# A change to a kernel

A Trainium2 kernel in raw Bass. Each change is traced through the code before it is run; then its result is given, and at the end why.

## The inputs

From the reference program:

~~~python
kernel_name = 'mk_perceiver_d1_seqx_r4_b6d09a'
~~~

The reference program's inputs, by name, type and shape:

~~~text
x: float32 [1, 128, 512]
ctx_2048: float32 [1, 12544, 512]
L0_xattn_Wq: float32 [512, 2048]
L0_xattn_Wk: float32 [512, 2048]
L0_xattn_Wv: float32 [512, 2048]
L0_xattn_Wo: float32 [2048, 512]
L0_attn_log_decay: float32 [16]
L0_attn_Wq: float32 [512, 512]
L0_attn_Wk: float32 [512, 512]
L0_attn_Wv: float32 [512, 512]
L0_attn_Wo: float32 [512, 512]
L0_attn_Wg1: float32 [512, 32]
L0_attn_Wg2: float32 [32, 512]
L0_attn_norm_w: float32 [512]
L0_ffn_w1: float32 [2048, 512]
L0_ffn_b1: float32 [2048]
L0_ffn_ln_g: float32 [2048]
L0_ffn_ln_b: float32 [2048]
L0_ffn_w2: float32 [512, 2048]
L0_ffn_b2: float32 [512]
~~~

## The kernel

This version passes the check below. Parts that the changes do not touch are left out, as marked.

~~~python
from contextlib import ExitStack
import concourse.bass as bass
from concourse import mybir
P = 128
D = 512
KC = D // P
H = 16
HD = 128
SKV = 12544
CT = 2
CW = CT * P
NCH = SKV // CW
CHW = KC * CW + CT * D
PW = CHW // H
QW = 4 * PW
F = 2048
AH = 16
AHD = D // AH
WP = 16
EPS = 1e-5
NP = H // 2
WIN = 3
RING = 4
BLK = 2 * P
SLOT = 2 * 7 * BLK
LAG = 2
# ... lines 27 to 29 left out
EXP_SCALE = float(HD) ** -0.5 / (CTX_SCALE * Q_SCALE)
# ... lines 31 to 47 left out
STEPS = make_steps()
NS = len(STEPS)
def user(c, last):
    of = [k for k, (_, a, w) in enumerate(STEPS) if a <= c < a + w]
    return of[-1] if last else of[0]
# ... lines 53 to 59 left out
def window(k):
    _, a, w = STEPS[k]
# ... lines 62 to 67 left out
def block_in(k, slot):
    _, a, w = STEPS[k]
    return next(c for c in range(a, a + w) if ring_slot(c) == slot)
def perceiver_layer(nc, x_d, ctx_d, qk_d, vo_d, aw_d, wg1_d, wg2_d, w12_d, ld_d, normw_d, b1_d,
                    lng_d, lnb_d, b2_d, ident_d, diff_d, mask_d, out_d):
    es = ExitStack()
    with es:
# ... lines 75 to 78 left out
        def sem(name):
            return es.enter_context(nc.semaphore(name))
        tern_d = nc.dram_tensor("tern_d", [2 * WP, P, D], BF16, kind="Internal").ap()
        TRW = 7 * BLK * RING
        QSW = 7 * BLK
        bulk = sb("bulk", TRW + NP * QSW)
        nring = sb("nring", TRW)
        acc = sb("acc", H * D)
        stage = sb("stage", 8 * BLK)
        prob = sb("prob", 8 * WIN * P)
        pp = sb("pp", 2 * 7 * WIN * P, F16)
        pt = sb("pt", 2 * 2 * 7 * WIN * P, F16)
        part_e = sb("part_e", WIN * P)
        part_u = sb("part_u", WIN * P)
# ... lines 93 to 97 left out
        ld = sb("ld", AH)
        nmax = sb("nmax", 2 * H)
        lsum = sb("lsum", H)
        rsum = sb("rsum", H)
        alpha = sb("alpha", H)
        mx = sb("mx", 4)
        rl = sb("rl", 2)
        wabs = sb("wabs", 2 * WP)
        wsc = sb("wsc", 8)
        st = sb("st", 64)
        mhalf = sb("mhalf", AH)
# ... lines 109 to 122 stand in the diff
        xin0, y0 = (pt[:, n * 2 * D:(n + 1) * 2 * D].bitcast(F32) for n in range(2))
        decay = stage
        late = pp[:, :].bitcast(F32)
        diff, mask, g1t, wg1 = (late[:, n * P:(n + 1) * P] for n in range(4))
        wg2 = late[:, 4 * P:4 * P + D]
        ms = late[:, 8 * P:8 * P + 4 * AH]
        x2 = prob[:, 5 * D:6 * D]
        xt, qt = acc[:, 8 * D:9 * D], acc[:, 9 * D:9 * D + 2 * HD]
        def acc_of(h):
            at = (h + 4) % H * D
            return acc[:, at:at + D]
        def qk_slot(i):
            return (acc[:, 0:2 * D], wst[:, :], acc[:, 6 * D:8 * D])[i % 3]
        def q32(ii):
            return prob[:, 0:8 * BLK] if ii == 1 else acc[:, 2 * D:6 * D]
# ... lines 138 to 144 left out
        def h_rows_t(n):
            return prob[:, n * D // 2:(n + 1) * D // 2].bitcast(BF16)
# ... lines 147 to 157 left out
        def q_part(e, lo, blk=0, n=1):
            at = 2 * TRW + ((e * 2 + lo) * 7 + blk) * BLK
# ... lines 160 to 164 left out
        ps_t = pb("ps_t", 1024)
        ps_v = pb("ps_v", 1024)
        ps_w = pb("ps_w", 1024)
        ps_u, ps_a = ps_v[:, 0:D], ps_v[:, D:2 * D]
# ... lines 169 to 171 left out
        def h_turned(n):
            return (ps_t, ps_s)[n // 2][:, (n % 2) * D:(n % 2) * D + D // 2].bitcast(BF16)
        def cols(k):
            return STEPS[k][2] * P
# ... lines 176 to 178 left out
            return ps_s[:, D - cols(k):D]
        def bank_b(k):
            return ps_t[:, D - cols(k):D]
        def bank_d(k):
            return ps_t[:, D:D + cols(k)]
        def row_of(g):
            return (ps_w, ps_v)[g][:, D - BLK:D + BLK]
        def heads_of(k):
            return 2 * STEPS[k][0], 2 * STEPS[k][0] + 1
        def visit(k):
# ... lines 189 to 200 stand in the diff
        in_w = [sem(f"in_w{k}") for k in range(2)]
        out_w = [sem(f"out_w{k}") for k in range(2)]
        in_tern = sem("in_tern")
        in_aw = sem("in_aw")
        in_aw2 = [sem(f"in_aw2{n}") for n in range(3)]
        in_bc = sem("in_bc")
        half_set = sem("half_set")
        dve = sem("dve")
        lnx = sem("lnx")
        lna = sem("lna")
# ... lines 211 to 231 left out
        s4_done = sem("s4_done")
# ... lines 233 to 242 left out
        lo_done = sem("lo_done")
# ... lines 244 to 249 left out
        v4_done = sem("v4_done")
# ... lines 251 to 257 left out
        l_done = sem("l_done")
        acc_done = [sem(f"acc_done{g}") for g in range(2)]
# ... lines 260 to 264 left out
        dec_p = sem("dec_p")
        dec_e = sem("dec_e")
        dec_m = sem("dec_m")
# ... lines 268 to 270 left out
        ut_cp = sem("ut_cp")
        o_mm = sem("o_mm")
        o_cp = sem("o_cp")
        out_mm = sem("out_mm")
# ... lines 275 to 314 left out
        def prob_part(k, blk, n=1):
            return prob[:, (blk + 1) * cols(k):(blk + 1 + n) * cols(k)]
        def prob_of(k, g):
            return prob_part(k, (V21, V12)[g], 2)
        def scores_of(k, g):
            n = cols(k)
            return (ps_s, ps_t)[g][:, D - n:D + n]
        def nmax_of(k, g, before=0):
            at = (visit(k) - before) % 2 * H + heads_of(k)[g]
# ... lines 324 to 330 left out
        def _(sp):
            def load_qk(g):
                if g >= 3:
                    sp.wait_ge(qk_mm, g - 2)
                sp.dma_start(qk_slot(g), qk_d[Q_ORDER[g]]).then_inc(in_qk[g % 3], 16)
            def load_ctx(c):
                if c:
                    sp.wait_ge(ctx_lo, 3 * c)
                for n, blk in enumerate((B11, B12, B21, B22)):
                    sp.dma_start(stage[:, blk * BLK:(blk + 1) * BLK].rearrange("p (c n) -> p c n", c=2),
                                 ctx_d[4 * c + n // 2].rearrange("p (c h n) -> p c h n", c=2, h=2)[:, :, n % 2]).then_inc(in_ctx, 16)
            def turn_n(c):
                sp.wait_ge(ctx_lo, 3 * (c + 1))
                if c >= RING:
                    sp.wait_ge(v4_done, user(c - RING, True) + 1)
                sp.dma_start_transpose(whole_slot(nring16, c).rearrange("p (t q) -> p t q", q=P),
                                       whole_slot(bulk16, c)).then_inc(in_nt[c % 2], 16)
            def turn_p(k, g):
                sp.wait_ge(lo_done, 5 * k + (2, 5)[g])
                if k >= LAG:
                    sp.wait_ge(v4_done, k - 1)
                at, n = p_at(k, g), (8, 6)[g] * cols(k)
                to = pt_at(k) + at
                sp.dma_start_transpose(pt[:, to:to + n].rearrange("p (t q) -> p t q", q=P), pp[:, at:at + n]).then_inc(in_pt[g], 16)
            sp.dma_start(xin0, x_d).then_inc(in_x, 16)
            sp.dma_start(ident[:, :], ident_d).then_inc(in_x, 16)
# ... lines 357 to 361 left out
            load_ctx(1)
            load_qk(6)
            load_qk(7)
            def load_w(n):
                if n >= 2 * WP + 2:
                    sp.wait_ge(w_quant, n - 2 * WP - 1)
                elif n >= 2:
                    sp.wait_ge(w_abs, n - 1)
                sp.dma_start(wst[:, (n % 2) * D:(n % 2 + 1) * D], w12_d[n % (2 * WP)]).then_inc(in_w[n % 2], 16)
            def store_w(n):
# ... lines 372 to 380 stand in the diff
                turn_p(k - 1, 1)
                for c in range(1, NCH):
                    if SPLIT_AT[c] == k - 2:
                        turn_n(c)
# ... lines 385 to 393 stand in the diff
                if 0 <= k - QUANT_AT + 1 < 4 * WP and (k - QUANT_AT) % 2:
                    load_w(2 * WP + (k - QUANT_AT + 1) // 2)
                if 0 <= k - QUANT_AT - 1 < 4 * WP and (k - QUANT_AT) % 2:
                    store_w((k - QUANT_AT - 1) // 2)
                for c in range(2, NCH):
                    if SPLIT_AT[c] == k + 2:
                        load_ctx(c)
            sp.wait_ge(s4_done, NS)
            sp.wait_ge(in_pt[1], 16 * NS)
            sp.dma_start(diff[:, :], diff_d).then_inc(in_const, 16)
            sp.dma_start(mask[:, :], mask_d).then_inc(in_const, 16)
# ... lines 405 to 426 stand in the diff
            sp.dma_start(out_d, slot(15)).then_inc(stored, 16)
            sp.wait_ge(stored, 16)
        @block.gpsimd
        def _(pool):
            nc.gpsimd.memset(mhalf[:, :], -0.5).then_inc(half_set, 1)
            pool.wait_ge(half_set, 1)
            def rsqrt_guess(n, out, var, w):
                pool.wait_ge(lnx, n)
                nc.gpsimd.tensor_tensor(out, var, mhalf[:, 0:w], ALU.pow).then_inc(lna, 1)
            rsqrt_guess(1, st[:, 9:10], st[:, 8:9], 1)
# ... lines 437 to 449 left out
            def sums(k):
                if not visit(k):
                    return
                pool.wait_ge(al_done, alphas(k))
                h = heads_of(k)[0]
                total = lsum[:, h:h + 2]
                for b, op in ((alpha, ALU.mult), (rsum, ALU.add)):
                    nc.gpsimd.tensor_tensor(total, total, b[:, h:h + 2], op).then_inc(l_done, 1)
                    totals[0] += 1
                    pool.wait_ge(l_done, totals[0])
            sum_t(0)
            for k in range(NS):
# ... lines 462 to 466 left out
                if k == ABS_AT + 2 * WP + 1:
                    pool.wait_ge(w_sum, 1)
                    nc.gpsimd.partition_all_reduce(wsc[:, 2:4], wsc[:, 0:2], P, bass.bass_isa.ReduceOp.add).then_inc(w_all, 1)
            sums(NS - 1)
# ... lines 471 to 476 left out
        def _(act):
            act.wait_ge(ytp, 1)
            nc.scalar.activation(xt[:, :], ps_t[:, 0:D], ACT.Copy).then_inc(ytc, 1)
# ... lines 480 to 484 left out
            def q_out(ii):
# ... lines 486 to 488 left out
                nc.scalar.activation(q_piece(2 * ii), ps_u[:, :], ACT.Copy, scale=Q_SCALE).then_inc(q_even, 1)
            def q_hi_part(ii):
                act.wait_ge(q_sum, 4 * (ii + 1))
                nc.scalar.activation(q_part(STEPS[ii][0], 0, 0, 7), q_blocks(ii), ACT.Copy).then_inc(q_hi, 1)
# ... lines 493 to 500 left out
            def exp_head(k, g):
                h = heads_of(k)[g]
                act.wait_ge(nm_done[g], k + 1)
                if k:
                    act.wait_ge(lo_done, 5 * k)
                    act.wait_ge(p_sum, 4 * k)
                if visit(k) > 1:
                    act.wait_ge(l_done, 2 * alphas(k - NP))
# ... lines 509 to 519 left out
            def value_a(k):
                act.wait_ge(v1_done, k + 1)
                if k:
                    act.wait_ge(acc_done[0], k)
                nc.scalar.activation(val_b, val_a, ACT.Copy).then_inc(va_copied, 1)
            def value_e_u(k):
                act.wait_ge(v5_done, k + 1)
                act.wait_ge(d_done, min(k + 1 + LAG, NS))
                nc.scalar.activation(part_e[:, 0:BLK], val_e, ACT.Copy).then_inc(ve_copied, 1)
                act.wait_ge(v6_done, k + 1)
                if k:
                    act.wait_ge(ve_done, k)
                nc.scalar.activation(part_v[:, :], val_b, ACT.Copy).then_inc(vu_copied, 1)
            def step(k):
                ii = k + 2
                act.wait_ge(s1_done, k + 1)
                nc.scalar.activation(bank_b(k), bank_a(k), ACT.Copy).then_inc(a_copied, 1)
                act.wait_ge(s5_done, k + 1)
                if k > LAG:
                    act.wait_ge(vd_done, k - LAG)
                nc.scalar.activation(part_e[:, 0:cols(k)], bank_e(k), ACT.Copy).then_inc(e_copied, 1)
                act.wait_ge(s6_done, k + 1)
                nc.scalar.activation(part_u[:, 0:cols(k)], bank_b(k), ACT.Copy).then_inc(u_copied, 1)
                if ii < NP:
                    q_copy(ii)
                if 0 <= k - ABS_AT < 2 * WP:
                    n = k - ABS_AT
                    piece = wst[:, (n % 2) * D:(n % 2 + 1) * D]
                    act.wait_ge(in_w[n % 2], 16 * (n // 2 + 1))
                    nc.scalar.activation(piece, piece, ACT.Abs, accum_out=wabs[:, n:n + 1]).then_inc(w_abs, 1)
                if ii < NP:
                    q_out(ii)
                exp_head(k, 0)
                if k >= LAG:
                    value_a(k - LAG)
                exp_head(k, 1)
                if k >= LAG:
                    value_e_u(k - LAG)
                hi_part(k, V22, 3, 0)
                hi_part(k, S1, 1, 1)
                hi_part(k, S3, 1, 2)
                hi_part(k, S2, 1, 3)
                hi_part(k, S4, 1, 4)
                if visit(k):
                    for g, h in enumerate(heads_of(k)):
                        last = nc.scalar.activation(alpha[:, h:h + 1], nmax_of(k, g, 1), ACT.Exp, bias=nmax_of(k, g), scale=-1.0)
                    last.then_inc(al_done, 1)
                if ii < NP:
                    q_hi_part(ii)
                split_hi(k + 1)
            q_copy(0)
            q_out(0)
            split_hi(-1)
            q_copy(1)
            q_hi_part(0)
            q_out(1)
            q_hi_part(1)
            for k in range(NS):
                step(k)
            for f in range(H):
                act.wait_ge(ut_mm, f + 1)
                if f >= 2:
# ... lines 582 to 593 stand in the diff
            nc.scalar.activation(slot(1), ps_t[:, 0:D], ACT.Copy).then_inc(ytc, 1)
            act.wait_ge(p_mm, 1)
            nc.scalar.activation(g1t[0:AHD, :], ps_a[0:AHD, 0:P], ACT.Copy).then_inc(g1_cp, 1)
            for n, src in enumerate((ps_s[:, 0:D], ps_s[:, D:2 * D])):
                act.wait_ge(p_mm, n + 2)
                nc.scalar.activation(slot(3 + 2 * n), src, ACT.Silu).then_inc(a_silu, 1)
            act.wait_ge(p_mm, 4)
            nc.scalar.activation(slot(12), ps_b[:, :], ACT.Tanh, scale=0.5).then_inc(a_exp, 1)
            act.wait_ge(p_mm, 5)
            nc.scalar.activation(slot(7), ps_a[:, :], ACT.Silu).then_inc(a_silu, 1)
            nc.scalar.activation(rl[0:1, 0:1], mhalf[0:1, 0:1], ACT.Gelu)
            act.wait_ge(at_mm, 1)
            nc.scalar.activation(slot(1), ps_t[:, 0:D], ACT.Copy).then_inc(at_cp, 1)
# ... lines 607 to 609 left out
            nc.scalar.activation(prob[:, :].bitcast(BF16)[:, 0:D], ps_a[:, 0:D // 2].bitcast(BF16), ACT.Copy).then_inc(f_tc, 1)
# ... lines 611 to 628 left out
        def _(v):
            chain = [0]
            def link(ins):
                chain[0] += 1
                ins.then_inc(dve, 1)
                v.wait_ge(dve, chain[0])
            guesses = [0]
            def refine(r, var, tmp):
                guesses[0] += 1
                v.wait_ge(lna, guesses[0])
                if var.shape[1] == 1:
                    link(nc.vector.scalar_tensor_tensor(tmp, r, var, r, ALU.mult, ALU.mult))
                else:
                    link(nc.vector.tensor_tensor(tmp, r, r, ALU.mult))
                    link(nc.vector.tensor_tensor(tmp, tmp, var, ALU.mult))
                link(nc.vector.tensor_scalar(tmp, tmp, -0.5, 1.5, ALU.mult, ALU.add))
                link(nc.vector.tensor_tensor(r, r, tmp, ALU.mult))
            def layer_norm(src, dst):
                link(nc.vector.bn_stats(st[:, 0:6], src))
                link(nc.vector.bn_aggr(st[:, 6:8], st[:, 0:6]))
                nc.vector.tensor_scalar(st[:, 8:9], st[:, 7:8], EPS, None, ALU.add).then_inc(lnx, 1)
                refine(st[:, 9:10], st[:, 8:9], st[:, 10:11])
                nc.vector.tensor_scalar(dst, src, st[:, 6:7], st[:, 9:10], ALU.subtract, ALU.mult).then_inc(ydone, 1)
            v.wait_ge(in_x, 32)
            link(nc.vector.tensor_copy(identb[:, :], ident[:, :]))
            layer_norm(xin0, y0)
            def q_out(ii):
# ... lines 656 to 658 left out
                nc.vector.tensor_scalar(q_piece(2 * ii + 1), ps_a[:, :], Q_SCALE, None, ALU.mult).then_inc(q_odd, 1)
            def q_four_sums(ii):
# ... lines 661 to 664 left out
                nc.vector.tensor_tensor(s1, a21, a22, ALU.add).then_inc(q_sum, 1)
# ... lines 666 to 670 left out
            def q_lo_part(ii):
                v.wait_ge(q_hi, ii + 1)
                nc.vector.tensor_tensor(q_part(STEPS[ii][0], 1, 0, 7), q_blocks(ii), q_part(STEPS[ii][0], 0, 0, 7),
                                        ALU.subtract).then_inc(q_lo, 1)
            PIECES = ((0, 3), (3, 2), (5, 2))
            def split_lo(k, n):
# ... lines 677 to 681 left out
                nc.vector.scalar_tensor_tensor(t_part(c, 1)[:, at:at + m], stage[:, at:at + m], CTX_SCALE,
                                               t_part(c, 0)[:, at:at + m], ALU.mult, ALU.subtract).then_inc(ctx_lo, 1)
            maxima = [0]
            def add_and_max(k, g):
                dst, a, b, done = ((bank_e(k), bank_e(k), part_u, e_done), (bank_d(k), bank_b(k), part_e, d_done))[g]
# ... lines 687 to 693 left out
            def nm_head(k, g):
# ... lines 695 to 702 left out
                else:
                    nc.vector.tensor_scalar(nmax_of(k, g), whole, -EXP_SCALE, None, ALU.mult).then_inc(nm_done[g], 1)
            def prob_sum(k, n):
                dst, a, b, op = ((S1, V21, V22, ALU.add), (S3, V21, V11, ALU.subtract),
                                 (S2, S1, V11, ALU.subtract), (S4, S2, V12, ALU.subtract))[n]
                if n == 0:
                    v.wait_ge(exp_done[0], k + 1)
                    if k:
                        v.wait_ge(lo_done, 5 * k)
# ... lines 712 to 718 left out
            def lo_part(k, blk, n, place):
                v.wait_ge(hi_done, 5 * k + place)
                nc.vector.scalar_tensor_tensor(pp_part(k, 1, blk, n), prob_part(k, blk, n), P_SCALE, pp_part(k, 0, blk, n),
                                               ALU.mult, ALU.subtract).then_inc(lo_done, 1)
            def add_values(k, g):
                if k < 0:
                    return
                h = heads_of(k)[g]
                v.wait_ge((v4_done, ve_done)[g], k + 1)
                if visit(k):
                    nc.vector.scalar_tensor_tensor(acc_of(h), acc_of(h), alpha[:, h:h + 1], row_of(g), ALU.mult,
                                                   ALU.add).then_inc(acc_done[g], 1)
                else:
                    nc.vector.tensor_copy(acc_of(h), row_of(g)).then_inc(acc_done[g], 1)
            def value_sum_d(k):
                v.wait_ge(v7_done, k + 1)
                v.wait_ge(ve_copied, k + 1)
                if k:
                    v.wait_ge(acc_done[0], k)
                nc.vector.tensor_tensor(val_d, val_b, part_e[:, 0:BLK], ALU.subtract).then_inc(vd_done, 1)
            def value_sum_e(k):
                v.wait_ge(v3_done, k + 1)
                v.wait_ge(vu_copied, k + 1)
                nc.vector.tensor_tensor(val_e, part_v[:, :], val_e, ALU.subtract).then_inc(ve_done, 1)
            def quant(k, m):
                if not 0 <= k - QUANT_AT < 4 * WP or (k - QUANT_AT) % 2:
# ... lines 745 to 747 left out
                if m == 0:
                    v.wait_ge(in_w[n % 2], 16 * (WP + n // 2 + 1))
                    nc.vector.tensor_scalar(piece, piece, wsc[:, 4 + n // WP:5 + n // WP], MAGIC, ALU.mult, ALU.add).then_inc(w_step, 1)
                elif m == 1:
                    v.wait_ge(w_step, 2 * n + 1)
                    nc.vector.tensor_scalar(piece, piece, -MAGIC, 1.0, ALU.add, ALU.min).then_inc(w_step, 1)
# ... lines 754 to 758 left out
            def step(k):
# ... lines 760 to 770 left out
                v.wait_ge(s4_done, k + 1)
# ... lines 772 to 776 left out
                if k == ABS_AT + 2 * WP + 1:
                    v.wait_ge(w_abs, 2 * WP)
                    nc.vector.tensor_reduce(wsc[:, 0:2], wabs[:, :].rearrange("p (m n) -> p m n", m=2), AX.X,
                                            ALU.add).then_inc(w_sum, 1)
                if k == QUANT_AT - 1:
                    v.wait_ge(w_all, 1)
                    link(nc.vector.tensor_scalar(wsc[:, 6:8], wsc[:, 2:4], 1.0 / (F * D), 1e-5, ALU.mult, ALU.max))
                    link(nc.vector.reciprocal(wsc[:, 4:6], wsc[:, 6:8]))
# ... lines 785 to 791 left out
                if k >= LAG:
                    value_sum_d(k - LAG)
# ... lines 794 to 802 left out
                if k >= LAG:
                    value_sum_e(k - LAG)
                add_values(k - LAG, 1)
                add_values(k - LAG, 0)
                quant(k, 2)
            q_out(0)
            q_four_sums(0)
            for n in range(3):
                split_lo(-1, n)
            q_out(1)
# ... lines 813 to 827 stand in the diff
                    v.wait_ge(ut_mm, f - 1)
                nc.vector.tensor_scalar(un[:, (f % 2) * D:(f % 2 + 1) * D], acc_of(h), rl[:, f % 2:f % 2 + 1],
                                        1.0 / (P_SCALE * CTX_SCALE), ALU.mult, ALU.mult).then_inc(un_done, 1)
            def o_copy(f):
# ... lines 832 to 865 stand in the diff
            layer_norm(x1[:, :], slot(0))
            v.wait_ge(dec_m, 4)
            for j in range(4):
                v.wait_ge(sc_mm, j + 1)
                src = (ps_s[:, 0:D], ps_s[:, D:2 * D], ps_t[:, 0:D], ps_t[:, D:2 * D])[j]
                nc.vector.tensor_tensor(slot(8 + j), src, decay[:, j * D:(j + 1) * D], ALU.mult).then_inc(sc_dec, 1)
            v.wait_ge(a_exp, 1)
            v.wait_ge(ao_mm, 1)
            link(nc.vector.scalar_tensor_tensor(slot(13), slot(12), 1.0, ps_u[:, :], ALU.add, ALU.mult))
            link(nc.vector.tensor_tensor(slot(14), slot(13), slot(13), ALU.mult))
            link(nc.vector.tensor_reduce(ms[:, 0:AH], slot(14).rearrange("p (h e) -> p h e", h=AH), AX.X, ALU.add))
            nc.vector.tensor_scalar(ms[:, AH:2 * AH], ms[:, 0:AH], 0.25 / AHD, EPS, ALU.mult, ALU.add).then_inc(lnx, 1)
            v.wait_ge(in_bc, 16 * 5)
            nc.vector.scalar_tensor_tensor(slot(13), slot(13), 0.5, nwb, ALU.mult, ALU.mult)
            refine(ms[:, 2 * AH:3 * AH], ms[:, AH:2 * AH], ms[:, 0:AH])
            nc.vector.tensor_tensor(slot(14).rearrange("p (h e) -> p h e", h=AH),
                                    slot(13).rearrange("p (h e) -> p h e", h=AH),
                                    ms[:, 2 * AH:3 * AH].rearrange("p (h o) -> p h o", o=1).to_broadcast([P, AH, AHD]),
                                    ALU.mult).then_inc(an_done, 1)
            v.wait_ge(x2_done, 1)
            def row_factors(w, both):
                refine(st[:, 13:14], st[:, 12:13], st[:, 10:11])
                if both:
                    link(nc.vector.tensor_tensor(st[:, 14:15], st[:, 9:10], st[:, 13:14], ALU.mult))
                f = st[:, 14:15] if both else st[:, 13:14]
                link(nc.vector.tensor_scalar(st[:, 17:18], st[:, 17:18], f, 1e-5, ALU.mult, ALU.max))
                link(nc.vector.reciprocal(st[:, 18:19], st[:, 17:18]))
                link(nc.vector.tensor_scalar(st[:, 18:19], st[:, 18:19], 127.0, f, ALU.mult, ALU.mult))
            def to_8_bits(y, dst, ready):
                link(nc.vector.tensor_scalar(y, y, st[:, 18:19], MAGIC, ALU.mult, ALU.add))
                link(nc.vector.tensor_scalar(y, y, MAGIC + 127.0, MAGIC - 128.0, ALU.min, ALU.max))
                nc.vector.tensor_scalar(dst, y, -MAGIC, None, ALU.add).then_inc(ready, 1)
            def back_factor(w):
                link(nc.vector.tensor_scalar(st[:, 19:20], st[:, 17:18], 1.0 / 127.0, wsc[:, 6 + w:7 + w], ALU.mult,
                                             ALU.mult))
            y = slot(0)
            link(nc.vector.bn_stats(st[:, 0:6], x2[:, :]))
            link(nc.vector.bn_aggr(st[:, 6:8], st[:, 0:6]))
            nc.vector.tensor_scalar(st[:, 8:9], st[:, 7:8], EPS, None, ALU.add).then_inc(lnx, 1)
            link(nc.vector.tensor_scalar(y, x2[:, :], st[:, 6:7], None, ALU.subtract))
            refine(st[:, 9:10], st[:, 8:9], st[:, 10:11])
            link(nc.vector.scalar_tensor_tensor(st[:, 12:13], st[:, 9:10], st[:, 7:8], st[:, 9:10], ALU.mult, ALU.mult))
            nc.vector.tensor_scalar(st[:, 12:13], st[:, 12:13], EPS, None, ALU.add).then_inc(lnx, 1)
            link(nc.vector.tensor_reduce(st[:, 17:18], y, AX.X, ALU.max, apply_absolute_value=True))
# ... lines 910 to 912 left out
            def h_in(n):
                v.wait_ge(h_mm, n + 1)
                src = (ps_s[:, 0:D], ps_s[:, D:2 * D], ps_t[:, 0:D], ps_t[:, D:2 * D])[n]
                nc.vector.scalar_tensor_tensor(slot(n), src, st[:, 19:20], b1b[:, n * D:(n + 1) * D], ALU.mult,
                                               ALU.add).then_inc(h_done, 1)
            def h_silu_of(n):
                v.wait_ge(h_exp, n + 1)
                nc.vector.scalar_tensor_tensor(slot(8 + n), slot(8 + n), 1.0, slot(n), ALU.add,
                                               ALU.mult).then_inc(h_silu, 1)
            def h_stats(n):
                v.wait_ge(h_gelu, n + 1)
                link(nc.vector.bn_stats(st[:, 24 + 6 * n:30 + 6 * n], slot(4 + n)))
# ... lines 925 to 936 left out
            link(nc.vector.bn_aggr(st[:, 6:8], st[:, 24:48]))
            nc.vector.tensor_scalar(st[:, 8:9], st[:, 7:8], EPS, None, ALU.add).then_inc(lnx, 1)
            for n in range(4):
                last = nc.vector.scalar_tensor_tensor(slot(n), slot(4 + n), st[:, 6:7], lngb[:, n * D:(n + 1) * D],
                                                      ALU.subtract, ALU.mult)
            link(last)
            refine(st[:, 9:10], st[:, 8:9], st[:, 10:11])
            for n in range(4):
                nc.vector.scalar_tensor_tensor(slot(n), slot(n), st[:, 9:10], lnbb[:, n * D:(n + 1) * D], ALU.mult,
                                               ALU.add).then_inc(h_norm, 1)
# ... lines 947 to 949 left out
            link(nc.vector.tensor_reduce(st[:, 16:17], st[:, 20:24], AX.X, ALU.add))
            nc.vector.tensor_scalar(st[:, 12:13], st[:, 16:17], 1.0 / F, EPS, ALU.mult, ALU.add).then_inc(lnx, 1)
            v.wait_ge(h_norm, 4)
            link(nc.vector.tensor_reduce(st[:, 49:50], slot(2, 2), AX.X, ALU.max, apply_absolute_value=True))
            link(nc.vector.tensor_tensor(st[:, 17:18], st[:, 48:49], st[:, 49:50], ALU.max))
# ... lines 955 to 958 left out
            link(nc.vector.tensor_tensor(slot(14), x2[:, :], b2b, ALU.add))
            v.wait_ge(f2_mm, 1)
            nc.vector.scalar_tensor_tensor(slot(15), ps_c[:, :], st[:, 19:20], slot(14), ALU.mult,
                                           ALU.add).then_inc(res, 1)
        @block.tensor
        def _(pe):
            mm = nc.tensor.matmul
            def transposes(dst, src, n, idn):
                for k in range(n):
                    last = nc.tensor.transpose(dst[:, k * P:(k + 1) * P], src[:, k * P:(k + 1) * P], idn[:, :])
                return last
            pe.wait_ge(ydone, 1)
            transposes(ps_t, y0, KC, ident).then_inc(ytp, 1)
# ... lines 972 to 974 left out
            def q_heads(ii):
                if ii >= 5:
                    pe.wait_ge(acc_done[0], ii - 4)
                for i in (2 * ii, 2 * ii + 1):
                    w = qk_slot(i)
                    pe.wait_ge(in_qk[i % 3], 16 * (i // 3 + 1))
                    for c in range(KC):
                        last = mm(ps_c[:, BLK + (i % 2) * HD:BLK + (i % 2 + 1) * HD], w[:, c * HD:(c + 1) * HD], xt[:, c * P:(c + 1) * P],
                                  start=(c == 0), stop=(c == KC - 1), skip_group_check=True)
                last.then_inc(q_mm, 1)
            def q_prime(i):
# ... lines 986 to 989 left out
                if i >= 10:
                    pe.wait_ge(acc_done[1], i // 2 - 4)
                for c in range(KC):
                    last = mm((ps_u, ps_a)[i % 2][:, c * P:(c + 1) * P], w[:, D + c * P:D + (c + 1) * P],
                              qt[:, (i % 2) * HD:(i % 2 + 1) * HD], start=True, stop=True)
                last.then_inc(qk_mm, 1)
            def product(k, dst, a, b, first, last):
                e = STEPS[k][0]
                for c in range(2):
                    for qlo, tlo in ((0, 0), (0, 1), (1, 0)):
                        at = 0
                        for run in window(k)[1]:
                            n = run[2]
                            out = dst[:, at:at + n * P]
                            ins = mm(out if n == 1 else out.rearrange("p (n m) -> p n m", m=P),
                                     q_part(e, qlo, a)[:, c * P:(c + 1) * P], t_moving(k, run, tlo, b, c),
                                     start=(first and c == 0 and qlo == 0 and tlo == 0 and at == 0),
                                     stop=(last and c == 1 and qlo == 1 and at + n * P == cols(k)), skip_group_check=True)
                            at += n * P
                return ins
            def value_product(k, dst, a, b, first, last):
                w = STEPS[k][2]
                g = a // GROUP
                for n, slot in enumerate(window(k)[0]):
                    c = block_in(k, slot)
                    for plo, clo in ((0, 0), (0, 1), (1, 0)):
                        tile = pt_at(k) + p_at(k, g, plo, a % GROUP) + n * P
                        ins = mm(dst, pt[:, tile:tile + P], n_part(c, clo, b), start=(first and n == 0 and plo == 0 and clo == 0),
                                 stop=(last and n == w - 1 and plo == 1), skip_group_check=True)
                return ins
            def values(k):
                _, lowest, w = STEPS[k]
                pe.wait_ge(in_pt[0], 16 * (k + 1))
                for c in range(max(lowest, lowest + w - 2), lowest + w):
                    turned(pe, c)
                if k:
                    pe.wait_ge(acc_done[0], k)
                    pe.wait_ge(acc_done[1], k)
                if k + 4 < NP:
                    pe.wait_ge(q_even, k + 5)
                value_product(k, val_a, V11, B22, True, False).then_inc(v1_done, 1)
                if k + 4 < NP:
                    pe.wait_ge(q_odd, k + 5)
                value_product(k, val_e, S1, T3, True, False).then_inc(v5_done, 1)
                pe.wait_ge(in_pt[1], 16 * (k + 1))
                pe.wait_ge(va_copied, k + 1)
                value_product(k, val_b, S2, T2, False, False).then_inc(v6_done, 1)
                value_product(k, val_a, V12, B21, False, True)
                pe.wait_ge(vu_copied, k + 1)
                value_product(k, val_b, S3, T1, False, False).then_inc(v7_done, 1)
                pe.wait_ge(ve_copied, k + 1)
                value_product(k, val_e, S4, B11, False, True).then_inc(v3_done, 1)
                pe.wait_ge(vd_done, k + 1)
                value_product(k, val_b, V22, T4, False, True).then_inc(v4_done, 1)
            def step(k):
                _, a, w = STEPS[k]
                if k < NP:
                    pe.wait_ge(q_lo, k + 1)
                if k:
                    pe.wait_ge(exp_done[0], k)
                pe.wait_ge(ctx_lo, 3 * (a + w))
                ii = k + 2
                product(k, bank_a(k), A11, B11, True, False).then_inc(s1_done, 1)
                product(k, bank_e(k), S1, T1, True, False).then_inc(s5_done, 1)
                pe.wait_ge(a_copied, k + 1)
                product(k, bank_b(k), S2, T2, False, False).then_inc(s6_done, 1)
                product(k, bank_a(k), A12, B21, False, True).then_inc(s2_done, 1)
                if ii < NP:
                    q_heads(ii)
                pe.wait_ge(u_copied, k + 1)
                product(k, bank_b(k), S3, T3, False, False).then_inc(s7_done, 1)
                pe.wait_ge(e_copied, k + 1)
                product(k, bank_e(k), S4, B22, False, True).then_inc(s3_done, 1)
                if ii < NP:
                    q_prime(2 * ii)
                pe.wait_ge(d_done, k + 1)
                product(k, bank_b(k), A22, T4, False, True).then_inc(s4_done, 1)
                if ii < NP:
                    q_prime(2 * ii + 1)
                if k >= LAG:
                    values(k - LAG)
            for ii in range(2):
                q_heads(ii)
                q_prime(2 * ii)
                q_prime(2 * ii + 1)
            for k in range(NS):
                step(k)
            def turn(f):
                pe.wait_ge(un_done, f + 1)
                pe.wait_ge(exp_done[0], NS)
                if f >= 2:
# ... lines 1081 to 1088 stand in the diff
                    pe.wait_ge(o_cp, f - 1)
                for c in range(KC):
                    half = (c + 2) % KC
                    last = mm(ps_t[:, (f % 2) * D:(f % 2) * D + HD], w[:, half * HD:(half + 1) * HD],
# ... lines 1093 to 1114 stand in the diff
                    mm(ps_s[:, 0:D], identb[:, :], wter[:, 0:D], start=True, stop=True)
            keep_warm(14)
            pe.wait_ge(ydone, 2)
            transposes(ps_t, acc, KC, ident).then_inc(ytp, 1)
            pe.wait_ge(ytc, 2)
            yt = slot(1)
            for c in range(KC):
                last = mm(ps_a[0:AHD, 0:P], wg1[:, c * AHD:(c + 1) * AHD], yt[:, c * P:(c + 1) * P], start=(c == 0),
                          stop=(c == KC - 1))
            last.then_inc(p_mm, 1)
            for n, (w, s) in enumerate(((aw_q, in_aw), (aw_k, in_aw2[0]))):
                pe.wait_ge(s, 16)
                for e in range(KC):
                    for c in range(KC):
                        last = mm(ps_s[:, n * D + e * P:n * D + (e + 1) * P], w[:, c * D + e * P:c * D + (e + 1) * P],
                                  yt[:, c * P:(c + 1) * P], start=(c == 0), stop=(c == KC - 1))
                last.then_inc(p_mm, 1)
            pe.wait_ge(g1_cp, 1)
            mm(ps_b[:, :], g1t[0:AHD, :], wg2[0:AHD, :], start=True, stop=True).then_inc(p_mm, 1)
            pe.wait_ge(in_aw2[1], 16)
            for c in range(KC):
                last = mm(ps_a[:, :], yt[:, c * P:(c + 1) * P], aw_v[:, c * D:(c + 1) * D], start=(c == 0),
                          stop=(c == KC - 1))
            last.then_inc(p_mm, 1)
            pe.wait_ge(a_silu, 2)
            for j in range(4):
                dst = (ps_s, ps_s, ps_t, ps_t)[j]
                for e in range(4):
                    last = mm(dst[:, (j % 2) * D + e * P:(j % 2) * D + (e + 1) * P],
                              slot(5)[AHD * j:AHD * (j + 1), e * P:(e + 1) * P],
                              slot(3)[AHD * j:AHD * (j + 1), e * P:(e + 1) * P], start=True, stop=True)
                last.then_inc(sc_mm, 1)
            pe.wait_ge(a_silu, 3)
            for j in range(4):
                pe.wait_ge(sc_dec, j + 1)
                for e in range(4):
                    h = 4 * e + j
                    last = mm(ps_u[:, h * AHD:(h + 1) * AHD], slot(8 + j)[:, e * P:(e + 1) * P],
                              slot(7)[:, h * AHD:(h + 1) * AHD], start=True, stop=True)
            last.then_inc(ao_mm, 1)
            mm(ps_c[:, :], ident[:, :], x1[:, :], start=True, stop=False)
            keep_warm(16)
            pe.wait_ge(an_done, 1)
            transposes(ps_t, slot(14), KC, ident).then_inc(at_mm, 1)
            pe.wait_ge(at_cp, 1)
            pe.wait_ge(in_aw2[2], 16)
            for c in range(KC):
                last = mm(ps_c[:, :], slot(1)[:, c * P:(c + 1) * P], aw_o[:, c * D:(c + 1) * D], start=False,
                          stop=(c == KC - 1))
            last.then_inc(ap_mm, 1)
            def second(n):
                pe.wait_ge(f2_tc, n + 1)
                for k in range(4):
                    c = 4 * n + k
                    last = mm(ps_c[:, :], h_rows_t(n)[:, k * P:(k + 1) * P], tern[:, WP * D + c * D:WP * D + (c + 1) * D],
                              start=(c == 0), stop=(c == WP - 1), skip_group_check=True)
                return last
            keep_warm(28)
            pe.wait_ge(f_q, 1)
            transposes(ps_a[:, 0:D // 2].bitcast(BF16), slot(2)[:, 0:D // 2].bitcast(BF16), KC, identb).then_inc(f_tp, 1)
            pe.wait_ge(f_tc, 1)
            pe.wait_ge(in_tern, 32)
            rows_t = prob[:, :].bitcast(BF16)
            for n in range(4):
                for c in range(KC):
                    dst = (ps_s, ps_s, ps_t, ps_t)[n]
                    last = mm(dst[:, (n % 2) * D:(n % 2 + 1) * D], rows_t[:, c * P:(c + 1) * P],
                              tern[:, c * F + n * D:c * F + (n + 1) * D], start=(c == 0), stop=(c == KC - 1))
                last.then_inc(h_mm, 1)
# ... lines 1184 to 1191 left out
            last = second(3)
            last.then_inc(f2_mm, 1)
def kernel(x, ctx_2048, L0_xattn_Wq, L0_xattn_Wk, L0_xattn_Wv, L0_xattn_Wo, L0_attn_log_decay, L0_attn_Wq,
# ... lines 1195 to 1203 left out
    ctx_t = ctx.reshape(NCH, CW, KC, P).transpose(0, 3, 2, 1).reshape(NCH, P, KC * CW)
    ctx_n = ctx.transpose(0, 2, 1, 3).reshape(NCH, P, CT * D)
    packed = np.concatenate([ctx_t, ctx_n], axis=2).reshape(NCH, P, 4, QW).transpose(0, 2, 1, 3)
    def heads(w):
        return np.asarray(w).reshape(KC, P, H, HD).transpose(2, 1, 0, 3).reshape(H, P, KC * HD)
    wk_t = np.asarray(L0_xattn_Wk).T.reshape(H, HD, D)
# ... lines 1210 to 1242 left out
~~~

## The check

Each version is built for the chip and then run in the instruction-level simulator with its race detector on. The run must end, and the outputs must be finite and agree with the reference within bounds. A version can fail by a data race, a semaphore race, a deadlock, NaN or inf, wrong values, a read of memory that it has not written, or a refusal by the build. The simulator fills memory that was never written with NaN and refuses most reads of bytes that still belong to an earlier tile. The race detector takes semaphore waits and drains, with what follows from them, as order. Queue order serves between TensorE's matmuls and transposes, except in the row-tile case below; on another engine it does not order a compute instruction's write after an earlier compute instruction's read, whatever the distance. It also counts as data races, when nothing orders them, two engines on one PSUM bank and 32-partition quadrant, reads included; two matmuls from different row tiles of one tiling mode into one bank and quadrant; and two Pool instructions in which different Q7 cores both read or both write the same 16 partitions, the cores being counted from each operand's start partition. A wait on an engine's compute instruction covers its earlier compute instructions. Most reads of SBUF or PSUM bytes last written under another tensor's name are refused, padding included.

## Change 1, to the kernel above

~~~diff
--- before.py
+++ after.py
@@ -109,14 +109,12 @@
         bulk16 = bulk[:, :].bitcast(F16)
         nring16 = nring[:, :].bitcast(F16)
         SL = 2 * D
-        un, ut, ot = prob[:, 0:2 * D], prob[:, 2 * D:4 * D], prob[:, 4 * D:4 * D + 2 * P]
-        VO = TRW + 3 * QSW
-        AQ = VO + 4 * SL
+        un, ut, ot = prob[:, 2 * D:4 * D], prob[:, 4 * D:6 * D], part_u[:, 0:3 * P]
+        VO, NVO = TRW + 3 * QSW, 8
         tern = bulk[:, 0:WP * D].bitcast(BF16)
         b1b, lngb = (bulk[:, WP * D + n * F:WP * D + (n + 1) * F] for n in range(2))
-        ring_vo = bulk[:, VO:AQ]
-        lnbb = bulk[:, AQ:AQ + F]
-        aw_q = bulk[:, AQ + F:AQ + F + KC * D]
+        ring_vo = bulk[:, VO:VO + NVO * SL]
+        aw_q, lnbb = (pt[:, n * 2 * F:(n + 1) * 2 * F].bitcast(F32) for n in range(2))
         b2b, nwb = wst[:, 0:D], wst[:, D:2 * D]
         aw_k, aw_v, aw_o = (nring[:, n * KC * D:(n + 1) * KC * D] for n in range(3))
         xin, x1 = (nring[:, 3 * KC * D + n * D:3 * KC * D + (n + 1) * D] for n in range(2))
@@ -189,12 +187,16 @@
             return sum(e == STEPS[k][0] for e, _, _ in STEPS[:k])
         def alphas(k):
             return sum(visit(i) > 0 for i in range(k + 1))
+        def vo_slot(f):
+            return ring_vo[:, (f % NVO) * SL:(f % NVO + 1) * SL]
+        def last_step(e):
+            return max(k for k, step in enumerate(STEPS) if step[0] == e)
         Q_ORDER = [h for k in range(NP) for h in heads_of(k)]
         ABS_AT, QUANT_AT = 10, 50
         in_x = sem("in_x")
         in_const = sem("in_const")
         in_qk = [sem(f"in_qk{k}") for k in range(3)]
-        in_vo = [sem(f"in_vo{k}") for k in range(4)]
+        in_vo = [sem(f"in_vo{k}") for k in range(NVO)]
         in_ctx = sem("in_ctx")
         in_nt = [sem(f"in_nt{g}") for g in range(2)]
         in_pt = [sem(f"in_pt{g}") for g in range(2)]
@@ -372,9 +374,9 @@
                 sp.wait_ge(w_quant, n + 1)
                 sp.dma_start(tern_d[n], wter[:, (n % 2) * D:(n % 2 + 1) * D]).then_inc(out_w[n % 2], 16)
             def load_vo(f):
-                if f >= 4:
-                    sp.wait_ge(out_mm, f - 3)
-                sp.dma_start(ring_vo[:, (f % 4) * SL:(f % 4 + 1) * SL], vo_d[Q_ORDER[f]]).then_inc(in_vo[f % 4], 16)
+                if f >= NVO:
+                    sp.wait_ge(out_mm, f - NVO + 1)
+                sp.dma_start(vo_slot(f), vo_d[Q_ORDER[f]]).then_inc(in_vo[f % NVO], 16)
             turn_n(0)
             for k in range(1, NS + 1):
                 turn_p(k - 1, 0)
@@ -385,9 +387,13 @@
                 for g in (2 * k + 6, 2 * k + 7):
                     if g < H:
                         load_qk(g)
-                if k == NS - 2:
-                    sp.wait_ge(s4_done, max(i for i, step in enumerate(STEPS) if step[0] == 5) + 1)
-                    for f in range(4):
+                if k == last_step(5) + 1:
+                    sp.wait_ge(s4_done, last_step(5) + 1)
+                    for f in range(5):
+                        load_vo(f)
+                if k == last_step(7) + 1:
+                    sp.wait_ge(s4_done, last_step(7) + 1)
+                    for f in range(5, NVO):
                         load_vo(f)
                 if 0 <= k - ABS_AT + 1 < 2 * WP:
                     load_w(k - ABS_AT + 1)
@@ -405,22 +411,21 @@
             sp.dma_start(ld[:, :], ld_d.rearrange("(o n) -> o n", o=1).to_broadcast([P, AH])).then_inc(in_const, 16)
             sp.dma_start(wg1[:, :], wg1_d).then_inc(in_const, 16)
             sp.dma_start(wg2[0:AHD, :], wg2_d).then_inc(in_const, 16)
+            for f in range(NVO, NVO + 3):
+                load_vo(f)
+            sp.wait_ge(v4_done, NS)
             sp.dma_start(aw_q, aw_d[0]).then_inc(in_aw, 16)
-            load_vo(4)
-            sp.wait_ge(v4_done, NS)
-            for n, w in enumerate((aw_k, aw_v, aw_o)):
+            for n, w in enumerate((aw_k, aw_v)):
+                load_vo(NVO + 3 + n)
                 sp.dma_start(w, aw_d[n + 1]).then_inc(in_aw2[n], 16)
-                load_vo(5 + n)
             sp.dma_start(xin, x_d).then_inc(in_xr, 16)
-            load_vo(8)
+            for f in range(NVO + 5, H):
+                load_vo(f)
+            sp.dma_start(aw_o, aw_d[3]).then_inc(in_aw2[2], 16)
             for n in range(2):
                 sp.wait_ge(out_w[n], 16 * WP)
-            for f in range(9, H):
-                load_vo(f)
-                if f in (11, 13):
-                    n = (f - 11) // 2
-                    sp.dma_start(tern[:, n * WP * D:(n + 1) * WP * D].rearrange("p (n d) -> p n d", d=D),
-                                 tern_d[n * WP:(n + 1) * WP].rearrange("n p d -> p n d")).then_inc(in_tern, 16)
+                sp.dma_start(tern[:, n * WP * D:(n + 1) * WP * D].rearrange("p (n d) -> p n d", d=D),
+                             tern_d[n * WP:(n + 1) * WP].rearrange("n p d -> p n d")).then_inc(in_tern, 16)
             for dst, src, n in ((nwb, normw_d, D), (b1b, b1_d, F), (lngb, lng_d, F), (lnbb, lnb_d, F), (b2b, b2_d, D)):
                 sp.dma_start(dst, src.rearrange("(o n) -> o n", o=1).to_broadcast([P, n])).then_inc(in_bc, 16)
             sp.wait_ge(res, 1)
@@ -582,12 +587,10 @@
                     act.wait_ge(o_mm, f - 1)
                 nc.scalar.activation(ut[:, (f % 2) * D:(f % 2 + 1) * D], ps_s[:, (f % 2) * D:(f % 2 + 1) * D],
                                      ACT.Copy).then_inc(ut_cp, 1)
-                if f == 0:
-                    value_a(NS - 2)
-                    value_e_u(NS - 2)
-                    value_a(NS - 1)
-                    value_e_u(NS - 1)
-                if f == 6:
+                if f in (2, 3):
+                    value_a(NS - 4 + f)
+                    value_e_u(NS - 4 + f)
+                if f == 8:
                     act.wait_ge(dec_p, 4)
                     nc.scalar.activation(decay[:, :], decay[:, :], ACT.Exp).then_inc(dec_e, 1)
             act.wait_ge(ytp, 2)
@@ -813,15 +816,14 @@
             q_lo_part(0)
             q_four_sums(1)
             q_lo_part(1)
-            for k in range(NS):
+            for k in range(NS - 1):
                 step(k)
-            v.wait_ge(lo_done, 5 * NS)
             def norm_head(f):
                 h = Q_ORDER[f]
-                if f == 0:
-                    v.wait_ge(l_done, 2 * alphas(NS - 1))
+                final = last_step(h // 2)
+                v.wait_ge(l_done, 2 * alphas(final))
                 for g in range(2):
-                    v.wait_ge(acc_done[g], NS - LAG if f < 2 else NS)
+                    v.wait_ge(acc_done[g], final + 1)
                 nc.vector.reciprocal(rl[:, f % 2:f % 2 + 1], lsum[:, h:h + 1]).then_inc(rl_done, 1)
                 v.wait_ge(rl_done, f + 1)
                 if f >= 2:
@@ -830,36 +832,33 @@
                                         1.0 / (P_SCALE * CTX_SCALE), ALU.mult, ALU.mult).then_inc(un_done, 1)
             def o_copy(f):
                 v.wait_ge(o_mm, f + 1)
-                if f >= 2:
-                    v.wait_ge(out_mm, f - 1)
-                nc.vector.tensor_copy(ot[:, (f % 2) * P:(f % 2 + 1) * P], ps_t[:, (f % 2) * D:(f % 2) * D + P]).then_inc(o_cp, 1)
+                if f >= 3:
+                    v.wait_ge(out_mm, f - 2)
+                nc.vector.tensor_copy(ot[:, (f % 3) * P:(f % 3 + 1) * P], ps_t[:, (f % 2) * D:(f % 2) * D + P]).then_inc(o_cp, 1)
+            v.wait_ge(lo_done, 5 * (NS - 1))
             norm_head(0)
             norm_head(1)
-            o_copy(0)
-            value_sum_d(NS - 2)
-            value_sum_e(NS - 2)
-            add_values(NS - 2, 1)
-            add_values(NS - 2, 0)
-            value_sum_d(NS - 1)
-            value_sum_e(NS - 1)
-            add_values(NS - 1, 1)
-            add_values(NS - 1, 0)
-            norm_head(2)
-            o_copy(1)
-            v.wait_ge(in_const, 16 * 5)
+            step(NS - 1)
             dec3 = decay[:, :].rearrange("p (j e t) -> p j e t", j=4, e=4)
             ld3 = ld[:, :].rearrange("p (e j o) -> p j e o", e=4, o=1)
             diff3 = diff[:, :].rearrange("p (o t) -> p o t", o=1).to_broadcast([P, 4, P])
             mask3 = mask[:, :].rearrange("p (o t) -> p o t", o=1).to_broadcast([P, 4, P])
-            for f in range(2, H):
-                if f + 1 < H:
-                    norm_head(f + 1)
+            for f in range(H):
+                if f + 2 < H:
+                    norm_head(f + 2)
                 o_copy(f)
-                if f < 6:
-                    nc.vector.tensor_tensor(dec3[:, f - 2], diff3, ld3[:, f - 2].to_broadcast([P, 4, P]), ALU.mult).then_inc(dec_p, 1)
-                elif 8 <= f < 12:
+                if f in (1, 2):
+                    k = NS - 3 + f
+                    value_sum_d(k)
+                    value_sum_e(k)
+                    add_values(k, 1)
+                    add_values(k, 0)
+                if 4 <= f < 8:
+                    v.wait_ge(in_const, 16 * 5)
+                    nc.vector.tensor_tensor(dec3[:, f - 4], diff3, ld3[:, f - 4].to_broadcast([P, 4, P]), ALU.mult).then_inc(dec_p, 1)
+                elif 10 <= f < 14:
                     v.wait_ge(dec_e, 1)
-                    nc.vector.tensor_tensor(dec3[:, f - 8], dec3[:, f - 8], mask3, ALU.mult).then_inc(dec_m, 1)
+                    nc.vector.tensor_tensor(dec3[:, f - 10], dec3[:, f - 10], mask3, ALU.mult).then_inc(dec_m, 1)
             v.wait_ge(out_mm, H)
             v.wait_ge(in_xr, 16)
             link(nc.vector.tensor_tensor(x1[:, :], ps_u[:, :], xin[:, :], ALU.add))
@@ -1081,8 +1080,8 @@
                     pe.wait_ge(ut_cp, f - 1)
                 transposes(ps_s[:, (f % 2) * D:(f % 2 + 1) * D], un[:, (f % 2) * D:(f % 2 + 1) * D], KC, ident).then_inc(ut_mm, 1)
             def finish(f):
-                w = ring_vo[:, (f % 4) * SL:(f % 4 + 1) * SL]
-                pe.wait_ge(in_vo[f % 4], 16 * (f // 4 + 1))
+                w = vo_slot(f)
+                pe.wait_ge(in_vo[f % NVO], 16 * (f // NVO + 1))
                 pe.wait_ge(exp_done[1], NS)
                 pe.wait_ge(ut_cp, f + 1)
                 if f >= 2:
@@ -1093,22 +1092,28 @@
                               ut[:, (f % 2) * D + c * P:(f % 2) * D + (c + 1) * P], start=(c == 0), stop=(c == KC - 1))
                 last.then_inc(o_mm, 1)
             def add_out(f):
-                w = ring_vo[:, (f % 4) * SL:(f % 4 + 1) * SL]
+                w = vo_slot(f)
                 pe.wait_ge(o_cp, f + 1)
-                mm(ps_u[:, :], ot[:, (f % 2) * P:(f % 2 + 1) * P], w[:, D:2 * D], start=(f == 0), stop=(f == H - 1),
+                mm(ps_u[:, :], ot[:, (f % 3) * P:(f % 3 + 1) * P], w[:, D:2 * D], start=(f == 0), stop=(f == H - 1),
                    skip_group_check=True).then_inc(out_mm, 1)
             turn(0)
             turn(1)
             finish(0)
-            values(NS - 2)
-            values(NS - 1)
             for f in range(1, H):
                 if f + 1 < H:
                     turn(f + 1)
                 finish(f)
-                if f == 1:
+                if f in (1, 2):
+                    values(NS - 3 + f)
+                if f == 3:
                     pe.wait_ge(acc_done[1], NS)
-                add_out(f - 1)
+                    pe.wait_ge(acc_done[0], NS)
+                    add_out(0)
+                if f == 4:
+                    add_out(1)
+                if f >= 4:
+                    add_out(f - 2)
+            add_out(H - 2)
             add_out(H - 1)
             def keep_warm(n):
                 for _ in range(n):
~~~

### Trace

1. Hunks in order.
 - Views: `un` moves to prob[1024:2048], `ut` to prob[2048:3072], and `ot` to part_u[0:384], three deep. `ring_vo` becomes eight slots from word VO=12544 of bulk; `aw_q` and `lnbb` move to pt.
 - Helpers `vo_slot` and `last_step`; `in_vo` grows to 8 semaphores.
 - `load_vo` uses modulus 8 and waits `out_mm` f-7.
 - SP loads slots 0-4 after `last_step(5)` and 5-7 after `last_step(7)`.
 - SP tail: loads 8-10, `v4_done`, aw_q, then a new order for aw_k, aw_v, xin, the remaining loads, aw_o and tern.
 - ACT: deferred value copies move to f=2,3; the decay Exp moves to f=8.
 - DVE: `norm_head(0)` and `norm_head(1)` precede `step(NS - 1)`, with per-head waits; norm runs two ahead, values at f=1,2, decay at 4-7 and 10-13.
 - PE: `values` after finish(1) and finish(2); `add_out` lags and starts at f=3.

2. Do the views fit? bulk has 7168 + 8*1792 = 21504 words, and ring_vo ends at 12544 + 8192 = 20736. pt has 10752 F16 elements, and the two views end at 8192. prob has 3072 words and part_u 384. tern, b1b and lngb end at 12288, below VO. All of them fit.

3. Do the vo slots hit live query blocks? `q_part` gives pair e the words 7168+1792e onward. Slots 0-4 cover 12544..17664, which is pairs 3, 4 and part of 5 (ending at 17920). Slots 5-7 cover 17664..20736, pairs 5, 6 and 7. The waits are `s4_done` at `last_step(5) + 1` and `last_step(7) + 1`. They suffice if pairs finish in the order 3,4,5 and 6 before 7. `make_steps` is left out. The old code placed its load at k == NS-2 with the pair 5 wait, which fits pair 5 ending by NS-3. `s4_done` comes from PE matmuls, which complete in order.

4. Does loading 8 and later block SP? `load_vo(8)` needs out_mm 1, given by add_out(0) at PE f=3; 9 and 10 need 2 and 3, both given at f=4. Loads 11, 12, 13, 14, 15 need 4..8, given at f=5..9. finish(8) and later come after the matching load has its count. The constants are issued before load 8, so the DVE `in_const` wait at f=4 does not depend on it. Finishes 0-7 use first loads issued inside the k loop. No cycle here. Each `in_vo` gets its second 16 only after PE consumed the first, so no count can be met by the wrong DMA.

5. Are pt and nring free for weights? `sp.wait_ge(v4_done, NS)` precedes aw_q, aw_k, aw_v, xin and aw_o; PE's last pt and nring reads are in `values(NS - 1)`, covered by that increment. lnbb follows on the same SP stream. PE waits `in_aw`, and DVE waits `in_bc`. tern needs the stores, and `out_w` is still waited for both parities.

6. Does the early `norm_head(0)` stall DVE? Before step(NS-1), DVE has issued add_values up to NS-4, so acc_done is NS-3. The wait is `last_step(h // 2) + 1`, satisfied if the first pair ends by NS-4. norm_head(2) and (3) run at acc_done NS-2 and need the second pair by NS-3; norm_head(4) runs at NS-1. With last round pairs in first-round order, the finals are NS-8, NS-7, NS-6. The l_done wait covers a Pool update several steps old. The unseen schedule decides this, and the earlier NS-2 placement agrees with that order.

7. Does un overwrite probabilities? Before norm_head(0), `v.wait_ge(lo_done, 5 * (NS - 1))` closes every reader of step NS-2: lo waits hi, which waits the exps and sums. The exps of NS-1 run beside un, with `prob_part` covering up to 8*cols words. With w=1 that is 1024, just below un's start; with w=2 or 3 it would overlap. 49 chunks in windows of 3 leave 16*3+1, so a final window of one chunk is natural, and un starting at 2D matches. The `ut` region is safe on the same ground. `make_steps` is not printed, so this stays the main uncertainty.

8. rl reuse on DVE: queue order does not order a write after an earlier read. norm_head(f+2) rewrites rl[f%2], read by un(f). norm_head(f+1) in between waits `rl_done` f+2, on an instruction after un(f), so it covers un(f). For f=0 that is norm_head(1), for f=1 norm_head(2), for f=13 norm_head(14). un itself waits ut_mm f-1, after turn(f-2).

9. ot in part_u: the last reader is add_and_max in DVE step(NS-1). o_copy(0) waits o_mm 1; finish(0) waits `exp_done[1]` NS, whose exp waits nm_done, a DVE instruction after that read. Reuse: o_copy(3) waits out_mm 1, which is add_out(0), its slot's reader; o_copy(15) waits 13, which is add_out(12). That closes the three-deep ring.

10. Deadlock at the tail.
 - PE f=1: turn(2) needs un_done 3 (DVE f=0, before o_copy(0)) and ut_cp 1. finish(1), then values(NS-2) need acc_done NS-2, given by step(NS-1), and va_copied NS-1.
 - ACT f=2 needs ut_mm 3 and o_mm 1, both already given, so value_a runs. vd_done comes from DVE f=1 after o_copy(1), whose o_mm 2 precedes values.
 - PE f=2: turn(3) uses norm_head(3), finish(2) uses ut_cp 3, issued before value_a(NS-2). values(NS-1) needs ACT f=3: ut_mm 4 and o_mm 2, both earlier. DVE f=2 needs o_mm 3, earlier.
 - PE f=3: turn(4) uses norm_head(4), then finish(3); acc_done NS arrives from DVE f=2.
 - PE f=4: finish needs o_cp 3; add_out(1) and (2) need o_cp 2 and 3. Middle f=8: o_copy(8) needs out_mm 6, add_out(5) at f=7. End: add_out(13) at f=15, then 14 and 15. All sixteen occur in order.

11. PSUM: turn uses ps_s bank f%2 guarded by ut_cp f-1; finish uses ps_t guarded by o_cp f-1 and `exp_done[1]`. add_out(0) starts ps_u only after both acc_done reach NS, so the deferred value rows in ps_v and ps_w have been read. No accumulation group is cleared midway, since ps_u sees nothing else.

12. part_e: value_e_u(NS-1) rewrites it after value_sum_d(NS-2) reads it. Its v5_done wait follows PE's `vd_done` wait of values(NS-2). part_v is guarded by ve_done.

13. Decay: dec_p 4 comes at DVE f=7; ACT waits at f=8 after its ut copy. DVE f=7 needs o_mm 8, hence ut_cp 8, already given. dec_m at f=10..13 waits dec_e and uses indices 0..3, four increments. ut now overlaps x2 in prob[2560:3072], but x2 belongs to the later attention stage, after out_mm H.

14. Weighing: every printed wait closes. The riskiest new access is the early un write ahead of the exps of step NS-1, ordered against NS-2 by `v.wait_ge(lo_done, 5 * (NS - 1))` and separated from NS-1 by address if its window is one chunk. If that does not hold, the probabilities of step NS-1 would overwrite un before PE reads it; a different pair order would give a stall. The forecast is a pass.

Verdict before the run: it passes the check (chance of passing: 81 in 100).

### Result

The version passed the check. It also gave the right result on a Trainium2 chip.

## Why change 1 passed

A near version failed with a data race:

~~~text
PsumBankConflict: PSUM bank conflict (core 0): PE WRITE(ps_t) and the earlier DVE READ(ps_t) both use PSUM bank 2, partitions 0-31, and nothing orders them: the earlier instruction is DVE instruction #3293 and engine PE is only synchronized with DVE instructions through #3292.
Prior Instruction I-17359 : DVE TensorCopy wait:S[o_mm]>=1 out=[dt.float32@part_u_set:[[384, 128], [1, 128]]] in=[dt.float32@ps_t_set:[[1024, 128], [1, 128]]]  update:S[o_cp]++1
[cut]
~~~

From that version to this one (the hunks that bear on the fault; 5 others are left out):

~~~diff
--- before.py
+++ after.py
@@ -833,7 +833,7 @@
             def o_copy(f):
                 v.wait_ge(o_mm, f + 1)
-                if f >= 2:
-                    v.wait_ge(out_mm, f - 1)
-                nc.vector.tensor_copy(ot[:, (f % 2) * P:(f % 2 + 1) * P], ps_t[:, (f % 2) * HD:(f % 2 + 1) * HD]).then_inc(o_cp, 1)
+                if f >= 3:
+                    v.wait_ge(out_mm, f - 2)
+                nc.vector.tensor_copy(ot[:, (f % 3) * P:(f % 3 + 1) * P], ps_t[:, (f % 2) * D:(f % 2) * D + P]).then_inc(o_cp, 1)
             v.wait_ge(lo_done, 5 * (NS - 1))
             norm_head(0)
@@ -1089,5 +1089,5 @@
                 for c in range(KC):
                     half = (c + 2) % KC
-                    last = mm(ps_t[:, (f % 2) * HD:(f % 2 + 1) * HD], w[:, half * HD:(half + 1) * HD],
+                    last = mm(ps_t[:, (f % 2) * D:(f % 2) * D + HD], w[:, half * HD:(half + 1) * HD],
                               ut[:, (f % 2) * D + c * P:(f % 2) * D + (c + 1) * P], start=(c == 0), stop=(c == KC - 1))
                 last.then_inc(o_mm, 1)
@@ -1104,7 +1104,15 @@
                     turn(f + 1)
                 finish(f)
-                add_out(f - 1)
-                if f in (1, 3):
-                    values(NS - 2 + f // 2)
+                if f in (1, 2):
+                    values(NS - 3 + f)
+                if f == 3:
+                    pe.wait_ge(acc_done[1], NS)
+                    pe.wait_ge(acc_done[0], NS)
+                    add_out(0)
+                if f == 4:
+                    add_out(1)
+                if f >= 4:
+                    add_out(f - 2)
+            add_out(H - 2)
             add_out(H - 1)
             def keep_warm(n):
~~~

The easiest place to break is the pair `finish(f)` on PE and `o_copy(f - 1)` on DVE, which may run side by side. `finish(f)` waits only `o_cp` f-1, which covers copies through f-2, and `finish(1)` has no such wait. What keeps them apart is the address: `ps_t[:, (f % 2) * D:(f % 2) * D + HD]` with D=512 puts odd and even f in different 2 KiB banks, and `o_copy` reads the same stride.

The near version used `ps_t[:, (f % 2) * HD:(f % 2 + 1) * HD]` on both sides, so both parities sat in one bank. Its message names a DVE TensorCopy waiting `S[o_mm]>=1` and writing `part_u_set`: `o_copy(0)`, #3293. PE is synchronized only through #3292. The PE write is likely `finish(1)`, because the first wait on `o_cp` 1 came after it, in `add_out(0)`. Disjoint columns do not help: the check and the PSUM page both count a collision per bank and 32-partition quadrant.

The sum stays in `ps_u`, as in the kernel above, which overlaps the value rows in `ps_v`. The two `acc_done` waits for NS before `add_out(0)` keep that safe.

The trace in hindsight. The forecast was right. Steps 10 and 11 decided it: the tail order and the PSUM guards. Step 11 is thin where the near version broke: "finish uses ps_t guarded by o_cp f-1" covers `o_copy(f - 2)`, but `o_copy(f - 1)` is kept off by the D stride into another bank, which the step never says for `ps_t`. Its reason for `ps_u` after both `acc_done` waits is sound. Steps 3, 6 and 7 rested on the left-out `make_steps`: pair order, finals and a one-chunk last window. The pass settles that no stall or detected race arises there; it does not print those values.

To carry over. When PSUM results of adjacent iterations are double-buffered between TensorE and VectorE, check which copy the wait really covers, and that the uncovered neighbour lies in another bank, not only in other columns.
